# A change to a kernel

A Trainium2 kernel in raw Bass. Each change is traced through the code before it is run; then its result is given, and at the end why.

## The inputs

From the reference program:

~~~python
kernel_name = 'mk_conv_seq_d4_conv_nchw192_r4_7481a6'
~~~

The reference program's inputs, by name, type and shape:

~~~text
x: float32 [16, 48, 16, 16]
L0_conv_en_g: float32 [48]
L0_conv_en_b: float32 [48]
L0_conv_n1_g: float32 [6, 48]
L0_conv_n1_b: float32 [6, 48]
L0_conv_qkv_w: float32 [6, 144, 48]
L0_conv_qkv_b: float32 [6, 144]
L0_conv_proj_w: float32 [6, 48, 48]
L0_conv_proj_b: float32 [6, 48]
L0_conv_rpb: float32 [6, 225, 6]
L0_conv_n2_g: float32 [6, 48]
L0_conv_n2_b: float32 [6, 48]
L0_conv_fc1_w: float32 [6, 192, 48]
L0_conv_fc1_b: float32 [6, 192]
L0_conv_fc2_w: float32 [6, 48, 192]
L0_conv_fc2_b: float32 [6, 48]
L0_conv_fn_g: float32 [48]
L0_conv_fn_b: float32 [48]
L0_conv_conv_w: float32 [48, 48, 3, 3]
L1_conv_norm1_g: float32 [48]
L1_conv_norm1_b: float32 [48]
L1_conv_w_sed: float32 [16, 48, 48]
L1_conv_proj_w: float32 [48, 48]
L1_conv_proj_b: float32 [48]
L1_conv_norm2_g: float32 [48]
L1_conv_norm2_b: float32 [48]
L1_conv_fc1_w: float32 [48, 192]
L1_conv_fc1_b: float32 [192]
L1_conv_fc2_w: float32 [192, 48]
L1_conv_fc2_b: float32 [48]
L2_conv_w1: float32 [12, 48]
L2_conv_gamma: float32 [12]
L2_conv_beta: float32 [12]
L2_conv_running_mean: float32 [12]
L2_conv_running_var: float32 [12]
L2_conv_w2: float32 [432, 12]
L2_conv_b2: float32 [432]
L2_conv_bias: float32 [48]
L3_conv_W_in: float32 [96, 48]
L3_conv_W_dw: float32 [96, 1, 3, 3]
L3_conv_b_dw: float32 [96]
L3_conv_W_xd: float32 [16, 96]
L3_conv_W_w: float32 [1152, 16]
L3_conv_W_l: float32 [384, 16]
L3_conv_W_u: float32 [384, 16]
L3_conv_W_d: float32 [384, 16]
L3_conv_w_m: float32 [4]
L3_conv_grn_gamma: float32 [96]
L3_conv_grn_beta: float32 [96]
L3_conv_ln_w: float32 [96]
L3_conv_ln_b: float32 [96]
L3_conv_W_out: float32 [48, 96]
~~~

## The kernel

This version passes the check below. Parts that the changes do not touch are left out, as marked.

~~~python
import numpy as np
from contextlib import ExitStack
import concourse.bass as bass
from concourse import mybir
from concourse.alu_op_type import AluOpType as ALU
F32 = mybir.dt.float32
BF16 = mybir.dt.bfloat16
ACT = mybir.ActivationFunctionType
AX = mybir.AxisListType
B, C, IMG = 16, 48, 16
HEADS, HD, BLOCKS, MLP = 6, 8, 6, 192
N = 64
CHUNK_B = 2
CHUNKS = B // CHUNK_B
EMBED = ((0, 1), (1, 4), (4, 8))
FIN_BANK, CONV_BANK, BACK_BANK = (0, 1, 2, 3, 2, 3, 2, 3), (0, 1, 4, 5), (6, 2, 7, 3)
SLOTS = BLOCKS * CHUNKS
TILES = 4
SC = HEADS * N
HP = HEADS // 2
VW = 2 * HD
VO = SC // HD + HEADS
PADW = IMG + 2
EPS, GATE_EPS = 1e-5, 1e-7
W_Q, W_K, W_V, W_1A, W_1B, W_PROJ, W_2B, W_2A, W_B2, W_GB = (int(n) for n in np.cumsum(
    [0, 120, 120, 96, 128, 128, 96, 96, 48, 48]))
W_COLS = W_GB + 4
WIN = 113
KA = C + 1
T_OFF = [0, 384, 1152, 1536, 2304, 2688]
T_COLS = 3456
L_OFF = [0, 384, 1920, 2304, 3840, 4224]
L_COLS = 5760
V_PROJ, V_PB, V_PCM, V_F1A, V_F1B, V_F2A, V_F2B, V_GA, V_GC, V_FB, V_YB = (int(n) for n in np.cumsum(
    [0, 192, 48, 256, 128, 128, 48, 112, 4, 2, 2]))
L1_COLS = V_YB + 2
DIN, G, HB = 96, 3, 3 * 512
LINE = 18 * 2
Q_XD, Q_OUT, Q_ONE, Q_IND, Q_BDW, Q_LN, Q_GRN, Q_WM, Q_MASK = (int(n) for n in np.cumsum(
    [0, 3 * 128, 6 * 112, 128, 4, 3, 6, 6, 4]))
L3_COLS = Q_MASK + 2
PIECES = ((0, 1024), (1024, HB))
U_W1, U_W2, U_BN, U_B2, U_BIAS = (int(n) for n in np.cumsum([0, 64, 4 * 112, 4, 4]))
L2_COLS = U_BIAS + 1
M_MEAN, M_VAR, M_GM, M_OUT, M_ALL = (int(n) for n in np.cumsum([0, 1, 1, 1, 2]))
A_YQ, A_LN, A_GUESS, A_SUM, A_OUT = 0, 3, 4, 5, 11
D_YC, D_YN, D_V2, D_ALL = (int(n) for n in np.cumsum([0, 3, 3, 6]))
X3_BANK = (3, 6, 7, 6, 7, 6)
TAIL_BANK = (6, 0)
PAIR_ORDER = (0, 2, 1, 3)
POOL_BANK = (0, 2, 1, 0)
PX_BANK = (4, 5, 6, 7, 6, 7, 6, 7)
Y_ADDED = [16 * (2 * u + 1 - u // 4) for u in range(7)]
class Step:
    pass
def build(nc, x_tok, wpack, rpb_raw, mask_in, ident_in, ident2_in, en_in, fn_in,
          conv_in, sed_in, sign_in, l1_in, l2_in,
          front_in, taps_in, gates_in, l3_in, spread_in, out):
    with ExitStack() as ctx:
        def sb(name, shape, dt=F32):
            return ctx.enter_context(nc.sbuf_tensor(name, shape, dt))
        l01_memory, l0_memory, l1_memory = (ctx.enter_context(ExitStack()) for _ in range(3))
        def l01(name, shape, dt=F32):
            return l01_memory.enter_context(nc.sbuf_tensor(name, shape, dt))
        def l1(name, shape, dt=F32):
            return l1_memory.enter_context(nc.sbuf_tensor(name, shape, dt))
        def l0(name, shape, dt=F32):
            return l0_memory.enter_context(nc.sbuf_tensor(name, shape, dt))
        def sem(name):
            return ctx.enter_context(nc.semaphore(name))
        def sems(name, n):
            return [sem(f"{name}{i}") for i in range(n)]
        def psum(name, banks):
            return ctx.enter_context(nc.psum_tensor(name, [128, banks, 512], F32))
        sc_bank, hid_bank = [psum("scores_a", 2), psum("scores_b", 2)], psum("wide", 2)
        y_bank, z_bank = psum("narrow", 1), psum("last", 1)
        ident = sb("ident", [128, 128])
        ident2 = sb("ident2", [128, 128], BF16)
        minus = sb("minus", [128, 128], BF16)
        a2 = sb("a2", [64 + C, 8, PADW, PADW])
        front_w = sb("front_w", [64 + C, DIN])
        taps_w = sb("taps_w", [64 + C, 6, DIN])
        gates_w = sb("gates_w", [128, 6 * 4 * DIN], BF16)
        l3w = sb("l3w", [128, L3_COLS])
        spread = sb("spread", [16, 4, 128])
        l2w = sb("l2w", [128, L2_COLS])
        neg_half8 = sb("neg_half8", [128, 16])
        half8 = sb("half8", [128, 8])
        gate_eps = sb("gate_eps", [128, 1])
        sed_w = l01("sed_w", [128, 6 * 768])
        rpb_sb = sed_w[0:N, 0:T_COLS]
        ypad = l01("ypad", [64 + C, B, PADW, PADW])
        conv_w = l01("conv_w", [64 + C, 6, 64])
        signs = l01("signs", [128, 288])
        l1w = l01("l1w", [128, L1_COLS])
        en_gb = l0("en_gb", [128, 2, C])
        fn_gb = l0("fn_gb", [120, 5])
        neg_half = l0("neg_half", [128, 16])
        perms = l0("perms", [128, 2, 128])
        wts = l0("wts", [128, BLOCKS, W_COLS])
        wmean = l0("wmean", [128, 6])
        bias_hm = l0("bias_hm", [128, T_COLS], BF16)
        bias_lm = l0("bias_lm", [128, L_COLS], BF16)
        x_all = l0("x_all", [128, CHUNKS, TILES, C])
        sqe = l0("sqe", [128, 16, C + 1])
        ste = l0("ste", [128, 4, CHUNKS * TILES])
        sqf, stf = l0("sqf", [128, TILES, C + 1]), l0("stf", [128, 2, TILES])
        zf = l0("zf", [128, 4, TILES, 64])
        st = []
        for s in range(2):
            t = Step()
            t.za, t.zb = l0(f"za{s}", [128, TILES, 64]), l0(f"zb{s}", [128, TILES, 64])
            t.sqa, t.sqb = l0(f"sqa{s}", [128, TILES, C + 1]), l0(f"sqb{s}", [128, TILES, C + 1])
            t.sta, t.stb = l0(f"sta{s}", [128, 2, TILES]), l0(f"stb{s}", [128, 2, TILES])
            t.xa, t.xb = l0(f"xa{s}", [128, 256]), l0(f"xb{s}", [128, 256])
            t.q = l0(f"q{s}", [120, 256])
            t.k = l0(f"k{s}", [120, 3, 256])
# ... lines 118 to 153 left out
        guess = sb("guess", [128, HB])
# ... lines 155 to 193 left out
        dve_step, sed_done, h_ready, proj1_done, fc1_done, g1_ready, fc2_done, yb_ready, y2_ready = (sem(n) for n in (
            "dve_step", "sed_done", "h_ready", "proj1_done", "fc1_done", "g1_ready", "fc2_done", "yb_ready", "y2_ready"))
# ... lines 196 to 204 left out
        y_added, recip_done, guess_ready, y_final = (sem(n) for n in (
            "y_added", "recip_done", "guess_ready", "y_final"))
# ... lines 207 to 270 left out
        def _(pool):
# ... lines 272 to 341 left out
            pool.memset(gate_eps[:], GATE_EPS).then_inc(late_set, 1)
# ... lines 343 to 413 left out
        def _(dve):
# ... lines 415 to 714 left out
                xc = chunk(xc1, e).rearrange("p t c -> p (t c)")
                step(dve.tensor_tensor(xc, B8[4 + e][:, 0:8 * C], xc, ALU.add))
            def second_normal(k):
                e = PAIR_ORDER[k]
                dve.wait_ge(rstd_ready, 4 + k + 1)
                dve.tensor_tensor(chunk(z2, e)[:, :, 0:C], chunk(xc1, e), b8(st1[:, e, 3]), ALU.mult).then_inc(norm_ready, 1)
            def take_map(e):
                dve.wait_ge(conv_done, e + 1)
                dve.tensor_copy(y2[:, 2 * e:2 * e + 2, :].rearrange("p b k -> p (b k)"), B8[CONV_BANK[e]][:]).then_inc(dve_maps, 1)
            take_map(1)
            for e in range(2):
                first_norm(e)
                first_normal(e)
            w = l1w[:, V_PROJ:V_PCM].rearrange("p (g c) -> p g c", c=C)
            step(dve.tensor_reduce(pmean[:], w, AX.X, ALU.add))
            dve.scalar_tensor_tensor(w, pmean[:].unsqueeze(2).to_broadcast([128, 5, C]), -1.0 / C, w, ALU.mult, ALU.add).then_inc(pb_ready, 1)
            dve.wait_ge(pb_ready, 1)
            step(dve.tensor_scalar(minus[:], ident[:], -1.0, None, ALU.mult))
            step(dve.tensor_tensor(taps_w[:], taps_w[:], front_w[:].unsqueeze(1).to_broadcast([64 + C, 6, DIN]), ALU.mult))
            take_map(3)
            for e in (2, 3):
                first_norm(e)
            for e in (2, 3):
                first_normal(e)
            dve.wait_ge(ld_gates, 16)
            for g in (4, 5):
                cols = graw[:, g * 4 * DIN:(g + 1) * 4 * DIN].rearrange("p (d c) -> p d c", d=4)
                step(dve.tensor_tensor(cols, cols, l3w[:, Q_WM:Q_WM + 4].unsqueeze(2).to_broadcast([128, 4, DIN]), ALU.mult))
            step(dve.tensor_copy(gpart[0][:], graw[:]))
            step(dve.scalar_tensor_tensor(graw[:], gpart[0][:], l3w[:, Q_MASK:Q_MASK + 1], graw[:], ALU.mult, ALU.add))
            step(dve.tensor_copy(gpart[1][:], graw[:]))
            step(dve.scalar_tensor_tensor(gates_w[:], gpart[1][:], l3w[:, Q_MASK + 1:Q_MASK + 2], graw[:], ALU.mult, ALU.add))
            add_projected(0)
            variance_1(0)
            for e in PAIR_ORDER[1:]:
                add_projected(e)
            second_normal(0)
            for k in (1, 2, 3):
                variance_1(PAIR_ORDER[k])
                if k > 1:
                    second_normal(k - 1)
            second_normal(3)
            def second_maps(k):
                e = PAIR_ORDER[k]
                dve.wait_ge(y2_ready, e + 1)
                dve.wait_ge(fc2_done, k + 1)
                step(dve.tensor_tensor(x2_pair(e), B8[e][0:64 + C, :].rearrange("p (i y x) -> p i y x", i=4, x=4),
                                       y2[0:64 + C, 2 * e:2 * e + 2, :].rearrange("p b (y x i) -> p i (b y) x", x=4, i=4), ALU.add))
                dve.tensor_reduce(pooled[:, 2 * e:2 * e + 2], x2[:, 2 * e:2 * e + 2, :, 1:1 + IMG], AX.XY, ALU.add).then_inc(pooled_ready, 1)
            def tap_weights(k):
                e = PAIR_ORDER[k]
                dve.wait_ge(wt_done, k + 1)
                dve.tensor_tensor(wt2[:, :, 2 * e:2 * e + 2], B8[POOL_BANK[k]][0:112, 8:16].rearrange("p (t b) -> p t b", t=4),
                                  l2w[0:112, U_B2:U_B2 + 4].unsqueeze(2).to_broadcast([112, 4, 2]), ALU.add).then_inc(wt_ready, 1)
            def row_taps(k):
                j0 = 2 * PAIR_ORDER[k]
                dve.wait_ge(wt_ready, k + 1)
                for tap in range(3):
                    for j in (j0, j0 + 1):
                        if tap:
                            dve.wait_ge(a_ready, 6 * k + 2 * tap - 1 + j - j0)
                        else:
                            dve.wait_ge(a_begun, 2 * k + j - j0 + 1)
                        dve.scalar_tensor_tensor(a2[:, j, 2:17, 1:17], x2[:, j, 0:15, tap:tap + 16], wt2[:, tap, j:j + 1],
                                                 a2[:, j, 2:17, 1:17], ALU.mult, ALU.add).then_inc(a_ready, 1)
            dve.wait_ge(late_set, 5)
            second_maps(0)
# ... lines 782 to 789 stand in the diff
            tap_weights(3)
            row_taps(2)
            row_taps(3)
            dve.wait_ge(a_ready, 24)
            def middle_px(c):
                dve.wait_ge(px_rest, c + 1)
                dve.tensor_copy(xb[32:64, c, :], B8[PX_BANK[c]][32:64, :]).then_inc(xb_mid, 1)
            def first_magnitudes():
                for g in range(G):
                    cols = slice(512 * g, 512 * (g + 1))
                    for k in (1, 2):
                        dve.wait_ge(first_abs, 2 * g + k)
                        dve.tensor_copy(gate[0][:, k, cols], B8[k][:]).then_inc(first_copied, 1)
                    for k in (1, 2):
                        if k == 2:
                            dve.wait_ge(first_added, 2 * g + 1)
                        dve.tensor_tensor(gsum[0][:, cols], gsum[0][:, cols], mag[k - 1][:, cols], ALU.add).then_inc(first_added, 1)
            def by_step(ap):
                return ap.rearrange("p (x k) -> p x k", x=16)
            def seen(hb, d, g):
                v = by_step((x3, x3t)[d % 2][:, hb, 512 * g:512 * (g + 1)])
                return v[:, ::-1] if d > 1 else v
            def states(g):
                return hst[:, :, g, 2:LINE - 2]
            def neighbours(x):
                row = hst[:, x, :, 0:32]
                return bass.AP(row.tensor, row.offset, [row.ap[0], [2, 3], [LINE, G], [1, 32]])
            def at_step(ap, x):
                return ap.rearrange("p (g x k) -> p g x k", g=G, x=16)[:, :, x]
            def unit(u):
                hb, d = u // 4, u % 4
                if u == 0:
                    first_magnitudes()
                sums = gsum[u % 2]
                for i in range(6):
                    g = i // 2
                    if i == 1 and d and u > 1:
                        dve.wait_ge(y_added, (Y_ADDED[u - 1] if d > 1 else Y_ADDED[u - 2]) - 16)
                    dve.wait_ge(lud_done, 9 * u + i + 1)
# ... lines 829 to 837 stand in the diff
                    dve.wait_ge(late_set, 10)
                for s in range(1, 8):
                    if s > 1:
                        dve.wait_ge(dve_step, chain[0] - 1)
                    for n in range(2):
                        if s > 1 and n:
                            dve.wait_ge(dve_step, chain[0] - 1)
                        x = 8 * n + s
                        gates = gate[u % 2][:].rearrange("p k (g x q) -> p k g x q", g=G, x=16)[:, :, :, x]
                        dve.tensor_tensor(prod[:, n], gates, neighbours(x - 1), ALU.mult).then_inc(dve_step, 1)
                        chain[0] += 1
                    for k in range(4):
                        for n in range(2):
                            dve.wait_ge(dve_step, chain[0] - 1)
                            x = 8 * n + s
                            t0, h = prod[:, n, 0], hst[:, x, :, 2:LINE - 2]
                            if k < 2:
                                op = dve.tensor_tensor(t0, t0, prod[:, n, 1 + k], ALU.add)
                            elif k == 2:
                                op = dve.tensor_tensor(t0, t0, at_step(sums[:], x), ALU.mult)
                            else:
                                op = dve.tensor_tensor(h, h, t0, ALU.subtract)
                            op.then_inc(dve_step, 1)
                            chain[0] += 1
                dve.wait_ge(dve_step, chain[0])
                if u:
                    dve.wait_ge(y_added, Y_ADDED[u - 1])
                for g in range(G):
                    dve.wait_ge(lud_done, 9 * u + 6 + g + 1)
                    dve.tensor_tensor(by_step(yo[:, 512 * g:512 * (g + 1)]), by_step(B8[3 + g][:]), states(g), ALU.mult).then_inc(lud_taken, 1)
                if u < 7:
                    dve.wait_ge(lud_taken, 9 * u + 9)
                else:
                    dve.wait_ge(y_added, Y_ADDED[6] + 16)
                    for g in range(G):
                        cols = slice(512 * g, 512 * (g + 1))
                        dve.wait_ge(lud_taken, 9 * u + 7 + g)
                        dve.tensor_tensor(ysum[hb][:, cols], ysum[hb][:, cols], yo[:, cols], ALU.add).then_inc(y_final, 1)
            def tail(hb, stages):
                yc = ysum[hb]
                if 0 in stages:
                    dve.wait_ge(tail_pe[hb], M_MEAN + 1)
                    if hb:
                        dve.wait_ge(y_final, 3)
                    for g in range(G):
                        cols = slice(512 * g, 512 * (g + 1))
                        dve.scalar_tensor_tensor(yc[:, cols], B8[TAIL_BANK[hb]][:], -1.0 / DIN, yc[:, cols], ALU.mult, ALU.add).then_inc(tail_dve[hb], 1)
                if 1 in stages:
                    r, t = mag[hb][:, 0:512], mag[hb][:, 512:1024]
                    dve.wait_ge(tail_act[hb], A_GUESS + 1)
                    step(dve.scalar_tensor_tensor(t, B8[TAIL_BANK[hb] + 1][:], DIN * EPS, r, ALU.add, ALU.mult))
                    step(dve.scalar_tensor_tensor(t, t, -0.5 / DIN, r, ALU.mult, ALU.mult))
                    step(dve.scalar_tensor_tensor(t, t, 1.5, r, ALU.add, ALU.mult))
                    for g in range(G):
                        cols = slice(512 * g, 512 * (g + 1))
                        dve.tensor_tensor(yqs[hb][:, cols], t, yc[:, cols], ALU.mult).then_inc(tail_dve[hb], 1)
                if 2 in stages:
                    def per_group(k):
                        return gxs[hb][:, k, 0:6].rearrange("p (g b) -> p g b", b=2)
                    dve.wait_ge(tail_pe[hb], M_GM + 1)
                    step(dve.tensor_scalar(gxs[hb][:, 2, 0:2], B8[TAIL_BANK[hb] + 1][:, 0:2], 1.0 / DIN, 1e-6, ALU.mult, ALU.add))
                    step(dve.reciprocal(gxs[hb][:, 3, 0:2], gxs[hb][:, 2, 0:2]))
                    step(dve.tensor_tensor(per_group(4), per_group(1), gxs[hb][:, 3, 0:2].unsqueeze(1).to_broadcast([128, G, 2]), ALU.mult))
                    for k, col in ((2, 0), (5, G)):
                        op = dve.tensor_tensor(per_group(k), per_group(4), fold[:, col:col + G].unsqueeze(2).to_broadcast([128, G, 2]), ALU.mult)
                        chain[0] += 1
# ... lines 904 to 931 left out
        def _(act):
# ... lines 933 to 1073 left out
            def squeeze_act(k):
                e = PAIR_ORDER[k]
                act.wait_ge(t_done, k + 1)
                act.activation(t2[:, 2 * e:2 * e + 2], B8[POOL_BANK[k]][0:64, 0:2], ACT.Relu, scale=l2w[0:64, U_BN:U_BN + 1],
                               bias=l2w[0:64, U_BN + 1:U_BN + 2]).then_inc(t_ready, 1)
# ... lines 1079 to 1085 left out
            second_affine(1)
            gelu_late(0, (2,))
            act.wait_ge(bn_ready, 6)
            for k in range(1, 4):
                if k > 1:
                    squeeze_act(k - 2)
                gelu_late(k, (0, 1))
                if k < 3:
                    second_affine(k + 1)
                gelu_late(k, (2,))
                if k == 2:
                    act.wait_ge(late_set, 8)
                if k > 1:
                    first_tap(k - 2)
            act.preload_act_table_set("natural_log_exp_and_others")
            def take_gates(u, g):
                cols = slice(512 * g, 512 * (g + 1))
                for k in range(3):
                    act.wait_ge(gate_done[k], 3 * u + g + 1)
                    if u == 1 and k and g == 0:
                        act.wait_ge(first_added, 6)
                    if u > 1 and k and g % 2 == 0:
                        act.wait_ge(sum_ready[g // 2], 32 * (u - 1))
                    op = act.activation((gsum[u % 2], mag[0], mag[1])[k][:, cols], B8[k][:], ACT.Abs)
                    if u == 0 and k:
                        op.then_inc(first_abs, 1)
                    else:
                        act.activation(gate[u % 2][:, k, cols], B8[k][:], ACT.Copy).then_inc(gate_taken[k], 1)
            def first_guess(u):
                for h, (lo, hi) in enumerate(PIECES):
                    if u:
                        act.wait_ge(sum_ready[h], 32 * u)
                    else:
                        act.wait_ge(first_added, (4, 6)[h])
                    if u and h == 0:
                        act.wait_ge(recip_done, 2 * u)
                    act.activation(guess[:, lo:hi], gsum[u % 2][:, lo:hi], ACT.Ln, bias=gate_eps[:]).then_inc(guess_ready, 1)
                for h, (lo, hi) in enumerate(PIECES):
                    act.wait_ge(guess_ready, 4 * u + h + 1)
                    act.activation(guess[:, lo:hi], guess[:, lo:hi], ACT.Exp, scale=-1.0).then_inc(guess_ready, 1)
            def take_x3(m):
                hb, g = m // 3, m % 3
                act.wait_ge(x3_done, m + 1)
                cols = slice(512 * g, 512 * (g + 1))
                straight = x3[:, hb, cols].rearrange("p (x y b) -> p b y x", y=16, b=2)
                crossed = x3t[:, hb, cols].rearrange("p (y x b) -> p b y x", x=16, b=2)
                for dst in (straight, crossed):
                    act.activation(dst, B8[X3_BANK[m]][:].rearrange("p (b y x) -> p b y x", b=2, x=16), ACT.Identity,
                                   bias=l3w[:, Q_BDW + g:Q_BDW + g + 1]).then_inc(x3_ready, 1)
            def round_px(c):
                act.wait_ge(px_done, c + 1)
                act.activation(xb[:, c, :], B8[PX_BANK[c]][:], ACT.Copy).then_inc(px_hi, 1)
            def middle_px(c):
                act.wait_ge(px_rest, c + 1)
                act.activation(xb[32:64, c, :], B8[PX_BANK[c]][32:64, :], ACT.Copy).then_inc(xb_mid, 1)
            def low_px(c):
                act.wait_ge(px_last, c + 1)
                act.activation(xb[96:128, c, :], B8[PX_BANK[c]][96:128, :], ACT.Copy).then_inc(xb_low, 1)
            def split_px(cs):
                for take in (round_px, middle_px, low_px):
                    for c in cs:
                        take(c)
            act.preload_act_table_set("natural_log_exp_and_others")
            act.wait_ge(a_ready, 12)
            for shift in range(2):
                src = a2[0:C, 2 * PAIR_ORDER[1]:2 * PAIR_ORDER[1] + 2, shift:PADW, :]
# ... lines 1152 to 1163 stand in the diff
            for g in range(G):
                take_gates(0, g)
            first_guess(0)
            def tail(hb, stages):
                yc = ysum[hb]
                if 0 in stages:
                    for g in range(G):
                        cols = slice(512 * g, 512 * (g + 1))
                        act.wait_ge(tail_dve[hb], D_YC + g + 1)
                        act.activation(yqs[hb][:, cols], yc[:, cols], ACT.Square).then_inc(tail_act[hb], 1)
                if 1 in stages:
                    r = mag[hb][:, 0:512]
                    act.wait_ge(tail_pe[hb], M_VAR + 1)
                    act.activation(r, B8[TAIL_BANK[hb] + 1][:], ACT.Ln, scale=1.0 / DIN, bias=fold[:, 9:10]).then_inc(tail_act[hb], 1)
                    act.wait_ge(tail_act[hb], A_LN + 1)
                    act.activation(r, r, ACT.Exp, scale=-0.5).then_inc(tail_act[hb], 1)
                if 2 in stages:
                    for g in range(G):
                        cols = slice(512 * g, 512 * (g + 1))
                        act.wait_ge(tail_dve[hb], D_YN + g + 1)
                        for b in range(2):
                            j = 2 * g + b
                            act.activation(yc[:, 512 * g + 256 * b:512 * g + 256 * b + 256], yqs[hb][:, cols].rearrange("p (q b) -> p b q", b=2)[:, b],
                                           ACT.Square, scale=l3w[:, Q_LN + g:Q_LN + g + 1], bias=l3w[:, Q_LN + G + g:Q_LN + G + g + 1],
                                           accum_out=gxs[hb][:, 0, j:j + 1]).then_inc(tail_act[hb], 1)
                if 3 in stages:
                    act.wait_ge(tail_dve[hb], D_V2 + 6)
                    for q in range(2):
                        act.wait_ge(tail_pe[hb], M_OUT + q + 1)
                        act.activation(ob[hb][:, q], B8[TAIL_BANK[hb] + q][0:64 + C, :], ACT.Copy).then_inc(tail_act[hb], 1)
            for u in range(1, 8):
                if u == 4:
                    split_px((6, 7))
                if u >= 2:
                    act.wait_ge(lud_taken, 9 * (u - 2) + 7)
                for g in range(G):
                    take_gates(u, g)
                if u == 1:
                    take_x3(3)
                    take_x3(4)
                if u == 2:
                    take_x3(5)
                if u == 3:
                    split_px((4, 5))
                first_guess(u)
            for stage in range(4):
                tail(0, (stage,))
                tail(1, (stage,))
        @block.tensor
        def _(pe):
            def windows_T(n):
                if not live(n):
                    return
                t = st[n % 2]
                pe.wait_ge(z1_ready, n + 1)
                if n >= 2:
                    pe.wait_ge(v_ready, n - 1)
                elif n == 1:
                    pe.wait_ge(xa_ready, 1)
                cols = y_ps[:, 0:256].rearrange("p (v b k) -> p b v k", v=2, b=2)
                for b in range(2):
                    z = t.za[:, 2 * b:2 * b + 2, :].rearrange("p u c -> p (u c)")
                    if shifted(n):
                        op = pe.transpose(cols[:, b], z, perms[:, 0])
                    else:
                        op = pe.transpose(cols[:, b].rearrange("p v (y i) -> p y v i", y=2), z, ident[:])
                op.then_inc(pe_wT, 1)
# ... lines 1231 to 1476 left out
                    op = pe.matmul(B8[m // 2][:, 256 * (m % 2):256 * (m % 2) + 256], sed_w[:, first:first + 128], xs[:, a, :],
                                   start=(a == 0), stop=(a == 5))
                if m % 2:
                    op.then_inc(sed_done, 1)
            pe.wait_ge(h_ready, 6)
            for e in range(4):
                dst = B8[4 + e][:, 0:8 * C].rearrange("p (i h c) -> p i h c", h=2, c=C)
                for h in range(2):
                    for j in range(2):
                        op = pe.matmul(dst[:, 2 * j:2 * j + 2, h], hs[:, j, tokens_of(e, h)], l1w[0:96, V_PROJ + 96 * j:V_PROJ + 96 * j + 96],
                                       start=True, stop=True)
                op.then_inc(proj1_done, 1)
            for e in range(4):
                for i in range(4):
                    for h in range(2):
                        pe.matmul(B8[e][64 * h:64 * h + 64, 128 * i:128 * i + 128], l1w[0:96, V_PCM + 64 * i:V_PCM + 64 * i + 64],
                                  hs[:, i // 2, tokens_of(e, h)], start=(i == 0), stop=False, skip_group_check=True)
            def second_T(k):
                e = PAIR_ORDER[k]
                pe.wait_ge(norm_ready, 4 + k + 1)
                if k:
                    pe.wait_ge(xs_ready, 8 + k)
                for i in range(4):
                    pair = z2[:, 8 * e + 2 * i:8 * e + 2 * i + 2, :].rearrange("p h k -> p (h k)")
                    op = pe.transpose(B8[4][0:112, 128 * i:128 * i + 128], pair[:, 0:112], ident[:])
                op.then_inc(zT_done, 1)
            def fc1_late(k, us):
                pe.wait_ge(xs_ready, 8 + k + 1)
                for u in us:
                    if k:
                        pe.wait_ge(g1_ready, 3 * (k - 1) + u + 1)
                    rows, col = ((slice(0, C), V_F1A), (slice(64, 64 + C), V_F1A), (slice(0, 64 + C), V_F1B))[u]
                    pe.matmul(B8[5 + u][:], l1w[rows, col:col + 128], xs2[rows, PAIR_ORDER[k], :], start=True, stop=True).then_inc(fc1_done, 1)
            def fc2_images(k):
                for h in range(2):
                    pe.wait_ge(g1_ready, 3 * k + h + 1)
                    pe.matmul(B8[PAIR_ORDER[k]][64 * h:64 * h + C, :], l1w[:, V_F2A:V_F2A + C], g1[:, k % 2, h, :], start=False, stop=False,
                              skip_group_check=True)
            def fc2_rest(k):
                pe.wait_ge(g1_ready, 3 * k + 3)
                pe.matmul(B8[PAIR_ORDER[k]][0:64 + C, :], l1w[:, V_F2B:V_F2B + 64 + C], g1[:, k % 2, 2, :], start=False, stop=True,
                          skip_group_check=True).then_inc(fc2_done, 1)
            def squeeze(k):
                e = PAIR_ORDER[k]
                pe.wait_ge(pooled_ready, k + 1)
                pe.matmul(B8[POOL_BANK[k]][0:64, 0:2], l2w[0:112, U_W1:U_W1 + 64], pooled[:, 2 * e:2 * e + 2], start=True, stop=True).then_inc(t_done, 1)
            def excite(k):
                e = PAIR_ORDER[k]
                pe.wait_ge(t_ready, k + 1)
                for tap in range(4):
                    op = pe.matmul(B8[POOL_BANK[k]][0:112, 8 + 2 * tap:10 + 2 * tap], l2w[0:64, U_W2 + 112 * tap:U_W2 + 112 * (tap + 1)],
                                   t2[:, 2 * e:2 * e + 2], start=True, stop=True)
                op.then_inc(wt_done, 1)
            second_T(0)
            fc1_late(0, (0, 1, 2))
            second_T(1)
            for k in range(4):
                fc2_images(k)
                if 0 < k < 3:
                    squeeze(k - 1)
                if k < 3:
                    fc1_late(k + 1, (0, 1))
                fc2_rest(k)
                if k < 3:
                    fc1_late(k + 1, (2,))
                if 0 < k < 3:
                    excite(k - 1)
# ... lines 1544 to 1550 stand in the diff
                for i in range(4):
                    op = pe.matmul(B8[bk][32 * i:32 * i + 32, :], gw[:, q, u % 4, cols], xb[:, 4 * hb + i, :], start=True, stop=True)
                op.then_inc(done, 1)
            def gates(u, groups=range(G)):
                for g in groups:
                    if u % 4 == 0 and g == 0:
                        pe.wait_ge(xb_mid, u + 4)
                        pe.wait_ge(xb_low, u + 4)
                    for k in range(3):
                        n = 3 * u + g
                        if k == 0 and n:
                            pe.wait_ge(gate_taken[0], n)
                        if k and 0 < n < 4:
                            pe.wait_ge(first_copied, 2 * n - 2 + k)
                        if k and n > 3:
                            pe.wait_ge(gate_taken[k], n - 3)
                        gate_mm(u, g, k, k, gate_done[k])
            pe.wait_ge(ld_late, 16 * 7)
            def conv3(*ms):
                for m in ms:
                    hb = m // 3
                    for h in range(2):
                        pe.wait_ge(maps_copied[h], 4 * hb + 4)
                    if m in (3, 4):
                        pe.wait_ge(xb_low, m)
                    if m == 5:
                        pe.wait_ge(x3_ready, 8)
                for part in range(2):
                    for kx in range(3):
                        for order in (ms, ) if part else [(m,) for m in ms]:
                            for i in range(4):
                                for m in order:
                                    hb, g = m // 3, m % 3
                                    j = 4 * (i % 2) + 2 * hb
                                    if part == 0:
                                        rows, ky, tap = slice(0, 64 + C), 0, kx
                                    elif m == ms[0]:
                                        rows, ky, tap = slice(0, C), 2, 3 + kx
                                    else:
                                        rows, ky, tap = slice(64, 64 + C), 1, 3 + kx
                                    op = pe.matmul(B8[X3_BANK[m]][32 * i:32 * i + 32, :], taps_w[rows, tap, 32 * g:32 * g + 32],
                                                   a3[i // 2][rows, j:j + 2, ky:ky + 16, kx:kx + 16],
                                                   start=(kx == 0 and part == 0), stop=(kx == 2 and part == 1))
                                    if part and kx == 2 and i == 3:
                                        op.then_inc(x3_done, 1)
            def project_px(cs):
                for c in cs:
                    if c < 4:
                        pe.wait_ge(x3_ready, 6)
                    elif c < 6:
                        pe.wait_ge(x3_ready, 12)
                    else:
                        pe.wait_ge(xb_low, c - 1)
                for g in range(G):
                    for c in cs:
                        rows = slice(32 * (c % 4), 32 * (c % 4) + 32)
                        op = pe.matmul(B8[PX_BANK[c]][:], l3w[rows, Q_XD + 128 * g:Q_XD + 128 * (g + 1)],
                                       x3[rows, c // 4, 512 * g:512 * (g + 1)], start=(g == 0), stop=(g == G - 1))
                        if g == G - 1:
                            op.then_inc(px_done, 1)
            def remainders_px(cs):
                for c in cs:
                    pe.wait_ge(px_hi, c + 1)
                    pe.matmul(B8[PX_BANK[c]][:], minus[:], xb[:, c, :], start=False, stop=True, skip_group_check=True).then_inc(px_rest, 1)
                for c in cs:
                    pe.wait_ge(xb_mid, c + 1)
                    pe.matmul(B8[PX_BANK[c]][96:128, :], minus[32:64, 32:64], xb[32:64, c, :], start=False, stop=True,
                              skip_group_check=True).then_inc(px_last, 1)
            def lud(u, i, g, q):
                n = 9 * u + i
                if n >= 3:
                    pe.wait_ge(lud_taken, n - 2)
                gate_mm(u, g, q, 3 + i % 3, lud_done)
            def in_gates(u):
                for i in range(6):
                    lud(u, i, i // 2, (3, 5)[i % 2])
            def out_gates(u):
                for g in range(G):
                    lud(u, 6 + g, g, 4)
            def tail(hb, stages):
                ones = l3w[:, Q_ONE:Q_ONE + 128]
                if 0 in stages:
                    if hb == 0:
                        pe.wait_ge(y_added, Y_ADDED[3])
                    else:
                        for k in range(2):
                            pe.wait_ge(gate_taken[k], (24, 21, 21)[k])
                    for g in range(G):
                        if hb:
                            pe.wait_ge(y_final, g + 1)
                        op = pe.matmul(B8[TAIL_BANK[hb]][:], ones, ysum[hb][:, 512 * g:512 * (g + 1)], start=(g == 0), stop=(g == G - 1))
                    op.then_inc(tail_pe[hb], 1)
                if 1 in stages:
                    for g in range(G):
                        pe.wait_ge(tail_act[hb], A_YQ + g + 1)
                        op = pe.matmul(B8[TAIL_BANK[hb] + 1][:], ones, yqs[hb][:, 512 * g:512 * (g + 1)], start=(g == 0), stop=(g == G - 1))
                    op.then_inc(tail_pe[hb], 1)
                if 2 in stages:
                    pe.wait_ge(tail_pool[hb], 1)
                    for g in range(G):
                        op = pe.matmul(B8[TAIL_BANK[hb] + 1][:, 0:2], ones, gxs[hb][:, 1, 2 * g:2 * g + 2], start=(g == 0), stop=(g == G - 1))
                    op.then_inc(tail_pe[hb], 1)
                if 3 in stages:
                    for q in range(2):
                        for g in range(G):
                            pe.wait_ge(tail_dve[hb], D_V2 + 2 * g + 2)
                            col = Q_OUT + 112 * (2 * g + q)
                            op = pe.matmul(B8[TAIL_BANK[hb] + q][0:112, :], l3w[:, col:col + 112], ysum[hb][:, 512 * g:512 * (g + 1)],
                                           start=(g == 0), stop=(g == G - 1))
# ... lines 1660 to 1667 stand in the diff
            for u in range(8):
                in_gates(u)
                if u == 0:
                    gates(1, (0,))
                if u < 7 and u != 3:
                    gates(u + 1, (1, 2))
                if u == 0:
                    conv3(3, 4)
                if u == 1:
                    conv3(5)
                if u == 3:
                    remainders_px((6, 7))
                    gates(4)
                out_gates(u)
                if u == 2:
                    project_px((4, 5))
                    remainders_px((4, 5))
                    project_px((6, 7))
                elif u < 6:
                    gates(u + 2, (0,))
            for stage in range(4):
                tail(0, (stage,))
                tail(1, (stage,))
def rel_pos_index():
    ws = 8
    coords = np.stack(np.meshgrid(np.arange(ws), np.arange(ws), indexing="ij")).reshape(2, -1)
    rel = (coords[:, :, None] - coords[:, None, :]).transpose(1, 2, 0)
    rel[:, :, 0] += ws - 1
    rel[:, :, 1] += ws - 1
    rel[:, :, 0] *= 2 * ws - 1
    return rel.sum(-1)
def window_order(shifted, v):
    order = []
    for sy in range(2):
        for sx in range(2):
            y0, x0 = (1 - sy if shifted else sy), (1 - sx if shifted and v == 1 else sx)
            for iy in range(4):
                for ix in range(4):
                    order.append((4 * y0 + iy) * 8 + 4 * x0 + ix)
    return np.array(order)
def attn_mask(u, v):
    ids = np.zeros((8, 8))
    if u == 1:
        ids[4:, :] += 2
    if v == 1:
        ids[:, 4:] += 1
    ids = ids.reshape(-1)
    return np.where(ids[None, :] != ids[:, None], -100.0, 0.0)
def bias_layout(rpb):
    rpi = rel_pos_index()
    tables = []
    for blk in range(BLOCKS):
        per_v = []
        for v in range(1 + blk % 2):
            o = window_order(blk % 2 == 1, v)
            per_v.append(rpb[blk][rpi[o][:, o]].transpose(0, 2, 1).reshape(N, 2, 3, N))
        tables.append(np.stack(per_v, 2).reshape(N, -1))
    mask = np.zeros((N, 2, 2, 2, 3, N))
    for u in range(2):
        for v in range(2):
            o = window_order(True, v)
            mask[:, u, :, v] = attn_mask(u, v)[o][:, o][:, None, None, :]
    return np.concatenate(tables, 1), mask.reshape(N, 1536)
def pack_l0(qkv_w, qkv_b, proj_w, proj_b, n1_g, n1_b, n2_g, n2_b, fc1_w, fc1_b, fc2_w, fc2_b):
    wp = np.zeros((BLOCKS, 128, W_COLS), np.float32)
    for l in range(BLOCKS):
# ... lines 1734 to 1891 left out
~~~

## The check

Each version is built for the chip and then run in the instruction-level simulator with its race detector on. The run must end, and the outputs must be finite and agree with the reference within bounds. A version can fail by a data race, a semaphore race, a deadlock, NaN or inf, wrong values, a read of memory that it has not written, or a refusal by the build. The simulator fills memory that was never written with NaN and refuses most reads of bytes that still belong to an earlier tile.

## Change 1, to the kernel above

~~~diff
--- before.py
+++ after.py
@@ -782,8 +782,8 @@
             second_maps(1)
             tap_weights(0)
             row_taps(0)
+            tap_weights(1)
             second_maps(2)
-            tap_weights(1)
             row_taps(1)
             second_maps(3)
             tap_weights(2)
@@ -829,9 +829,10 @@
                     dst = by_step((xd if d else ysum[hb])[:, 512 * g:512 * (g + 1)]) if i % 2 else states(g)
                     dve.tensor_tensor(dst, by_step(B8[3 + i % 3][:]), seen(hb, d, g), ALU.mult).then_inc(lud_taken, 1)
                 dve.wait_ge(guess_ready, 4 * u + 4)
-                dve.scalar_tensor_tensor(sums[:], sums[:], GATE_EPS, guess[:], ALU.add, ALU.mult).then_inc(recip_done, 1)
+                scanned, near = (v.rearrange("p (j k) -> p j k", k=256)[:, :, 32:256] for v in (sums[:], guess[:]))
+                dve.scalar_tensor_tensor(scanned, scanned, GATE_EPS, near, ALU.add, ALU.mult).then_inc(recip_done, 1)
                 dve.wait_ge(recip_done, 2 * u + 1)
-                dve.scalar_tensor_tensor(sums[:], sums[:], -2.0, guess[:], ALU.add, ALU.mult).then_inc(recip_done, 1)
+                dve.scalar_tensor_tensor(scanned, scanned, -2.0, near, ALU.add, ALU.mult).then_inc(recip_done, 1)
                 dve.wait_ge(recip_done, 2 * u + 2)
                 dve.wait_ge(lud_taken, 9 * u + 6)
                 if u == 0:
@@ -1152,12 +1153,12 @@
                 dst = a3[0][64 * shift:64 * shift + C, 2 * PAIR_ORDER[1]:2 * PAIR_ORDER[1] + 2, 0:PADW - shift, :]
                 act.activation(dst.rearrange("p b y x -> p b (y x)"), src.rearrange("p b y x -> p b (y x)"), ACT.Copy).then_inc(maps_copied[0], 1)
             squeeze_act(2)
-            squeeze_act(3)
             take_x3(0)
             take_x3(1)
             first_tap(2)
+            squeeze_act(3)
+            take_x3(2)
             first_tap(3)
-            take_x3(2)
             for take in (round_px, low_px):
                 for c in range(4):
                     take(c)
@@ -1544,7 +1545,6 @@
                 if k < 2:
                     second_T(k + 2)
             squeeze(2)
-            squeeze(3)
             gw = gates_w[:].rearrange("p (g d c) -> p g d c", g=6, d=4)
             def gate_mm(u, g, q, bk, done):
                 hb, cols = u // 4, slice(32 * g, 32 * g + 32)
@@ -1660,8 +1660,9 @@
                         op.then_inc(tail_pe[hb], 1)
             conv3(0, 1)
             excite(2)
+            squeeze(3)
+            conv3(2)
             excite(3)
-            conv3(2)
             project_px(range(4))
             remainders_px(range(4))
             gates(0)
~~~

### Trace

1. Hunks in order.
 - DVE: `tap_weights(1)` moves ahead of `second_maps(2)`. It touches bank 2 and wt_done / wt_ready.
 - DVE `unit`: both reciprocal steps work on `[:, :, 32:256]` views of `sums` and `guess`.
 - ACT: `squeeze_act(3)` moves from before `take_x3(0)` to after `first_tap(2)`, and `take_x3(2)` moves ahead of `first_tap(3)`. These touch t_done, t_ready, x3_done and x3_ready.
 - PE: `squeeze(3)` leaves its place before the convs.
 - PE: the order becomes conv3(0, 1), excite(2), squeeze(3), conv3(2), excite(3). These touch banks 3, 6, 7, 0, 1 and pooled_ready.

2. Can the earlier `tap_weights(1)` wait for ever? It waits `wt_done, 2`, which comes from excite(1) in the PE loop at k=2. That needs t_ready 2 from squeeze_act(1), at k=3 of the ACT loop, which needs t_done 2 from squeeze(1), which needs pooled_ready 2 from second_maps(1). second_maps(1) is earlier on DVE. On PE, fc2_rest(2) and fc1_late(3) stand before excite(1) and wait g1_ready and xs_ready, not pooled_ready 3. No printed link leads back to second_maps(2). row_taps(0) still has wt_ready 1, and row_taps(1) has wt_ready 2.

3. Reciprocal slices: 1536 columns split as 6 × 256. Each 256 is eight steps of 32, so 32:256 keeps s = 1..7. The printed consumer is `at_step(sums[:], x)` with x = 8n+s, s in 1..7, so the skipped steps 0 and 8 are not needed there. ACT still fills all of guess and gsum through Ln and Exp. Both views have shape [128, 6, 224] in SBUF, and the increments are unchanged. This is legal, and the values read are the same.

4. Does the squeeze/excite chain for k=3 deadlock? DVE runs second_maps(3), tap_weights(2), tap_weights(3), row_taps(2).
 - tap_weights(3) needs wt_done 4 from excite(3), then t_ready 4 from squeeze_act(3), which now stands behind first_tap(2).
 - The body of first_tap is left out. In the old order it already ran before row_taps(2) could, and it now needs wt_ready 3, given by tap_weights(2), which precedes tap_weights(3).
 - PE excite(2) needs t_ready 3 from squeeze_act(2), which is before take_x3(0).
 - squeeze(3) needs pooled_ready 4, and second_maps(3) comes before tap_weights(2).
 - take_x3(2) needs x3_done 3 from conv3(2), which now precedes excite(3).
 The printed waits hold no cycle.

5. Banks for the moved pool matmuls: squeeze(3) writes bank 0, last read by tap_weights(0), and pooled_ready 4 comes later on DVE. gates(0) writes banks 0, 1, 2 after `pe.wait_ge(xb_mid, u + 4)`. DVE makes the c < 4 middle copies after its `a_ready, 24` wait, beyond tap_weights(3). Those banks are covered.

6. What did the old `squeeze(3)` hold back? It carried `pe.wait_ge(pooled_ready, k + 1)`, which is pooled_ready 4, in front of everything later on PE. The fourth increment is the reduce in second_maps(3). That routine first reads `B8[e][0:64 + C, :]` with e = PAIR_ORDER[3] = 3, so bank 3, partitions 0 to 111. The reduce depends on x2, which that add writes and which step() orders (its body is left out).

7. Who writes bank 3 next? conv3(0, 1) with m=0 writes `B8[X3_BANK[m]][32 * i:32 * i + 32, :]`, and X3_BANK[0] = 3, for i = 0..3 over all four quadrants. Formerly pooled_ready 4 stood in front of it. Now squeeze(3) comes after this conv.

8. Does another wait take over? conv3(0, 1) waits `maps_copied[h]` 4 for h = 0, 1, and m is not 3, 4 or 5. The ACT copies into a3[0] follow `act.wait_ge(a_ready, 12)`. The twelfth a_ready is the last of row_taps(1), and DVE reaches second_maps(3) only after issuing that. So a_ready 12 says nothing of second_maps(3). The copier for `maps_copied[1]` is left out; the images it needs are pairs 0 and 2 (j = 0 and 4), which are also complete at a_ready 12. squeeze(2), just before, waits only pooled_ready 3. ld_late concerns a load. PE's own fc2_done 4 precedes the DVE read, so it orders the wrong side.

9. The window: after row_taps(1), DVE may be reading bank 3 while PE writes it with conv3(0), whose first matmul has start=True and overwrites the sum. The Trainium skill's PSUM page says TensorE writing and VectorE reading one bank and quadrant at once is a collision, and that the hardware does not arbitrate. Even without overlap in time, no semaphore edge joins the two accesses.

10. Remaining place: bank 6 for m=1 and bank 7 for m=2 were last used by fc1_late, read by gelu_late on ACT. The ACT copies behind maps_copied[0] come after those gelus, so these banks look covered. Only bank 3 is exposed.

11. Weighing: the chain has no visible deadlock and the sliced reciprocal is sound. The unordered pair is second_maps(3) reading bank 3 against conv3(0) writing it, opened by moving the pooled_ready 4 wait behind that conv. The forecast is a data race. Wrong values could follow on some schedules, but the detector should report the race first. The one reservation is a hidden wait in the left-out code behind maps_copied[1].

Verdict before the run: it fails with a data race (chance of passing: 5 in 100).

### Result

The version failed with a data race.

~~~text
PsumBankConflict: PSUM bank conflict (core 0): PE WRITE(scores_b) and the earlier DVE READ(scores_b) both use PSUM bank 3, partitions 0-31, and nothing orders them: the earlier instruction is DVE instruction #1284 and engine PE is only synchronized with DVE instructions through #1283.
Prior Instruction I-3555 : DVE TensorTensor wait:S[fc2_done]>=4 out=[dt.float32@x2_set+1729:[[2304, 112], [1, 4], [18, 32], [4, 4]]] in=[dt.float32@scores_b_set+512:[[1024, 112], [1, 512]], dt.float32@y2_set+1536:[[2048, 112], [1, 4], [4, 128]]] op=AluOpType.add  update:S[dve_step]++1
Current Instruction I-12314 :  PE Matmult wait:S[maps_copied1]>=4 out=[dt.float32@scores_b_set+512:[[1024, 32], [1, 512]]] in=[dt.float32@a30_set:[[2592, 112], [324, 2], [18, 16], [1, 16]], dt.float32@taps_w_set:[[576, 112], [1, 32]]] start_tensor_calc=True stop_tensor_calc=False tile_size=(128, 32) tile_position=(0, 0) 
~~~

## Trying a fix

Steps 6 to 9 found it: instruction #1284 is the `fc2_done` 4 read of bank 3 in `second_maps(3)`, and the PE matmul behind `maps_copied1` 4 is `conv3(0)`. PE knows DVE only through #1283. The repair must put `pooled_ready` 4 before `conv3(0, 1)`, leaving `squeeze(3)` where the change moved it.

~~~diff
--- before.py
+++ after.py
@@ -1659,4 +1659,5 @@
                                            start=(g == 0), stop=(g == G - 1))
                         op.then_inc(tail_pe[hb], 1)
+            pe.wait_ge(pooled_ready, 4)
             conv3(0, 1)
             excite(2)
~~~

The fourth `pooled_ready` comes from the reduce that follows the bank 3 add, so all four quadrants are free when `conv3(0)` starts. `second_maps(3)` waits for `fc2_done` 4, issued earlier on PE, so no printed cycle appears. Banks 6 and 7 are covered by `g1_ready` 12. The remaining risk is a second fault around the moved `first_tap` and `take_x3` calls or a left-out reader of `sums`; it looks small. Chance of passing: 88 in 100.

The patched version passed the check.

The pass confirms that `pooled_ready` 4 ahead of `conv3(0, 1)` closes the conflict; the patched version was not run on a chip. It cures the fault with more order than needed: `conv3(1)` on bank 6 and `excite(2)` on bank 1 wait too, and with `conv3(0)` they stand behind `pooled_ready` 4 again, as they did before the change. The wait is not the only possible repair: another bank in `X3_BANK[0]` might do. Bank 4 looks free there, but the code that reads it after `second_T` is left out, and this is untested. The forecast's `g1_ready` 12 cover rests on the left-out `gelu_late`. No run tested the other hunks alone.

## Why change 1 failed

The deciding rule is on the Trainium skill's PSUM page: a TensorE write and a VectorE read of one bank × quadrant must be kept apart by a semaphore, because the hardware does not arbitrate, and colliding reads mostly return wrong data. Before the change, the wait inside `squeeze(3)` did this for the convolutions behind it. The failing code leaves the overlap possible, so a run on a chip could end with an error and wrong values.

The trace in hindsight. The forecast of a data race was right, and steps 6 to 9 decided it. Step 8 left the copier of `maps_copied[1]` open; the message settles it, since PE still lacked the DVE read after that wait. Step 3 was wrong that Ln and Exp fill `gsum`: they fill only `guess`, while `take_gates` writes `gsum` with Abs and Ln reads it. The forecast did not turn on this. Step 4 rested on the unseen body of `first_tap`, and step 10 on that of `gelu_late`. The patched version keeps the reordered chain and the 32:256 slices and passes, so within the check their deadlock and value doubts close. With the added wait in place, no second fault showed at banks 6 and 7.

To carry over. When a semaphore wait moves later on TensorE, alone or with the matmul that carried it, check every instruction that now runs before it. What that instruction reads must already be written, and each PSUM bank × quadrant that it writes must be ordered by some other wait after the last VectorE or ScalarE access there.
